# Group norm, forward Fourier transform, blocked Hermitian solve per frequency, inverse transform

A Trainium2 kernel in raw Bass, and a series of changes to it. Each change is traced through the code, then its result is given.

The first block transposes the weights on the tensor engine, forms 25 shift matrices and stores block rows of them in `terms`. The second block normalises `x` by groups and writes its forward transform to `xhat`. A loop of 5 batches then solves 116 frequencies at a time: `form` and `rows` build the matrices in `U`, and for each of 8 row blocks `factor` inverts a 16-column diagonal block on the vector engine, `apply` scales the row, and `part`, `last` and `add` update later rows. The solution goes to `yhat`, and the last block transforms it back and combines it with `x`. Explicit semaphores order the engines, and within the vector engine the `chain` counter orders dependent instructions.

## The inputs

The reference program's inputs, by name, type and shape:

~~~text
x: float32 [32, 128, 32, 32]
L0_conv_weight: float32 [128, 127, 3, 3]
L0_conv_bias: float32 [128]
~~~

## The kernel

This version passes the check below. Parts that the changes do not touch are left out, as marked.

~~~python
import numpy as np
import concourse.bass as bass
from concourse import mybir
from contextlib import ExitStack
F32 = mybir.dt.float32
I32 = mybir.dt.int32
ALU = mybir.AluOpType
ACT = mybir.ActivationFunctionType
AX = mybir.AxisListType
P = 128
NB, C, CI, H = 32, 128, 127, 32
HW = H * H
N = H + 2
BATCHES, QUADS, G = 5, 29, 4
FB = QUADS * G
NF = BATCHES * 2 * FB
B = 16
NP = C // B
COLS = C + NB
HALF = NB // 2
ROWC = 2 * FB
SP_ = 32
GROUPS = [(s, min(3, QUADS - s)) for s in range(0, QUADS, 3)]
NG = len(GROUPS)
SHIFTS = [(a, b) for a in range(-2, 3) for b in range(-2, 3) if (a, b) != (0, 0)] + [(0, 0)]
ND = len(SHIFTS)
TRI = [sum(C - B * r for r in range(p)) for p in range(NP + 1)]
EPS_REL = 1e-5 / CI
K2S = list(range(1, N // 2)) + [0, N // 2]
NK2 = len(K2S)
NFREQ = BATCHES * FB
HC = 3
FT_W = 8 * NK2 + 4 * N + 4 * H + HC * H
CONST_AT, CONST_W = {}, 0
# ... lines 35 to 38 left out
def frequencies():
    f = [(k1, k2) for k2 in list(range(1, N // 2)) for k1 in range(N)]
    f += [(k1, k2) for k2 in (0, N // 2) for k1 in range(N // 2 + 1)]
    return np.array(f).reshape(BATCHES, G, QUADS, 2).transpose(0, 2, 1, 3)
# ... lines 43 to 74 left out
def tables():
# ... lines 76 to 106 left out
    return [np.ascontiguousarray(a, np.float32) for a in (fourier_tables(), coef, epsc, const)]
def spread(ap, axis, n):
    a = ap.unsqueeze(axis)
    shape = list(a.shape)
    shape[axis] = n
    return a.to_broadcast(shape)
def build(nc, x, w, bias, fourier, coef, epsc, const, out):
    ctx = ExitStack()
    with ctx:
        arena = ctx.enter_context(nc.sbuf_tensor("arena", [P, 53100], F32))
        psum = [ctx.enter_context(nc.psum_tensor(f"bank{i}", [P, 512], F32)) for i in range(8)]
        shift_mats = nc.dram_tensor("shift_mats", (ND, C, C), F32).ap()
        xhat = nc.dram_tensor("xhat", (BATCHES, NP, P, 2 * QUADS * HALF), F32).ap()
        yhat = nc.dram_tensor("yhat", (2, NFREQ, NB * C), F32).ap()
        class Carve:
            def __init__(self, at):
                self.at = at
# ... lines 124 to 135 left out
        K = {n: consts[:, a:a + wd] for n, (a, wd) in CONST_AT.items()}
# ... lines 137 to 140 left out
        BASE = keep.at
# ... lines 142 to 150 left out
        with ExitStack() as es:
            sem = lambda n: es.enter_context(nc.semaphore(n))
            s_const, s_w, s_tab, s_wt, s_wt_copied, s_a, s_a_copied = map(
                sem, ["s_const", "s_w", "s_tab", "s_wt", "s_wt_copied", "s_a", "s_a_copied"])
            s_chain, s_diag, s_trace, s_shift, s_ad_out, s_terms, s_zero = map(
                sem, ["s_chain", "s_diag", "s_trace", "s_shift", "s_ad_out", "s_terms", "s_zero"])
            per = 4
            nbank = (ND + per - 1) // per
            with nc.Block() as block:
                @block.sync
                def _(sp):
                    sp.dma_start(w_sb, w).then_inc(s_w, 16)
                    sp.dma_start(consts, const).then_inc(s_const, 16)
                    sp.dma_start(bias_t, bias).then_inc(s_const, 16)
                    sp.dma_start(eps_tab, epsc.rearrange("p (a b) -> p a b", b=ND)).then_inc(s_tab, 16)
                    sp.wait_ge(s_shift, 1)
                    sp.dma_start(shift_mats.rearrange("d i j -> i d j"), shift_sb).then_inc(s_ad_out, 16)
                    sp.wait_ge(s_ad_out, 16)
                    sp.wait_ge(s_zero, 1)
                    for p in range(NP):
                        for ch in range(3):
                            for slot in range(8):
                                sp.dma_start(terms[slot * B:slot * B + B, ch, TRI[p]:TRI[p + 1]],
                                             shift_mats[ch * 8 + slot, B * p:B * p + B, B * p:]).then_inc(s_terms, 16)
                        sp.dma_start(terms[0:B, 3, TRI[p]:TRI[p + 1]],
                                     shift_mats[24, B * p:B * p + B, B * p:]).then_inc(s_terms, 16)
                    sp.wait_ge(s_terms, 16 * NP * ND)
                @block.gpsimd
                def _(pool):
                    pool.memset(terms[:, 3, :], 0.0).then_inc(s_zero, 1)
                @block.tensor
                def _(pe):
                    pe.wait_ge(s_w, 16)
                    pe.wait_ge(s_const, 32)
                    for t in range(9):
                        ins = pe.transpose(psum[t // 4][0:CI, (t % 4) * C:(t % 4) * C + C],
                                           w_sb.rearrange("o (c t) -> o c t", t=9)[:, :, t], K["ident"])
                    ins.then_inc(s_wt, 1)
                    pe.wait_ge(s_wt_copied, 1)
                    for n, (d1, d2) in enumerate(SHIFTS):
                        if n % per == 0 and n // per >= 2:
                            pe.wait_ge(s_a_copied, n // per - 1)
                        pairs = [(a1, a2) for a1 in range(3) for a2 in range(3)
                                 if 0 <= a1 - d1 < 3 and 0 <= a2 - d2 < 3]
                        for m, (a1, a2) in enumerate(pairs):
                            ins = pe.matmul(psum[4 + (n // per) % 2][:, (n % per) * C:(n % per) * C + C],
                                            w_t[0:CI, 3 * a1 + a2, :], w_t[0:CI, 3 * (a1 - d1) + a2 - d2, :],
                                            start=m == 0, stop=m == len(pairs) - 1)
                        if n % per == per - 1 or n == ND - 1:
                            ins.then_inc(s_a, 1)
                    pe.wait_ge(s_diag, 1)
                    pe.matmul(psum[3][:, 0:ND], K["trace"], diag_sum, start=True, stop=True).then_inc(s_trace, 1)
                @block.scalar
                def _(act):
                    act.wait_ge(s_wt, 1)
                    for bank in range(3):
                        n = min(4, 9 - 4 * bank)
                        ins = act.copy(w_t[0:CI, 4 * bank:4 * bank + n, :],
                                       psum[bank][0:CI, 0:n * C].rearrange("p (t c) -> p t c", c=C))
                    ins.then_inc(s_wt_copied, 1)
                    for g in range(nbank):
                        n = min(per, ND - per * g)
                        act.wait_ge(s_a, g + 1)
                        act.copy(shift_sb[:, per * g:per * g + n, :],
                                 psum[4 + g % 2][:, 0:n * C].rearrange("p (t c) -> p t c", c=C)).then_inc(s_a_copied, 1)
                @block.vector
                def _(dve):
                    n = [0]
                    def link(ins):
                        n[0] += 1
                        ins.then_inc(s_chain, 1)
                        dve.wait_ge(s_chain, n[0])
                    ident_d = spread(K["ident"], 1, ND)
                    dve.wait_ge(s_const, 32)
                    dve.wait_ge(s_a_copied, nbank)
                    link(dve.tensor_tensor(diag, shift_sb, ident_d, ALU.mult))
                    dve.tensor_reduce(diag_sum, diag, AX.X, ALU.add).then_inc(s_diag, 1)
                    dve.wait_ge(s_trace, 1)
                    link(dve.tensor_copy(e_d, psum[3][:, 0:ND]))
                    link(dve.tensor_tensor(diag, ident_d, spread(e_d, 2, C), ALU.mult))
                    dve.tensor_tensor(shift_sb, shift_sb, diag, ALU.add).then_inc(s_shift, 1)
                    dve.wait_ge(s_tab, 16)
                    link(dve.tensor_tensor(eps_prod, eps_tab, spread(e_d, 1, BATCHES * QUADS), ALU.mult))
                    dve.tensor_reduce(eps_all, eps_prod, AX.X, ALU.add)
# ... lines 235 to 247 left out
        with ExitStack() as es:
            sem = lambda n: es.enter_context(nc.semaphore(n))
# ... lines 250 to 254 left out
            with nc.Block() as block:
                @block.sync
                def _(sp):
                    for h in range(2):
                        for q in range(4):
                            if h:
                                sp.wait_ge(s_ta, 2 * (4 * q + 4))
                            sp.dma_start(x_half[:, 4 * q:4 * q + 4, :],
                                         x[h * HALF + 4 * q:h * HALF + 4 * q + 4].rearrange("b c n -> c b n")).then_inc(s_x[q], 16)
                        if h == 0:
                            sp.dma_start(tab, fourier).then_inc(s_tab, 16)
                    for h in range(2):
                        sp.wait_ge(s_s2_cp, 3 * (h + 1) * HALF)
                        for p in range(NP):
                            for bt in range(BATCHES):
                                for r in range(2):
                                    src = xs[p * B:p * B + B, r, bt * FB:(bt + 1) * FB, :].rearrange(
                                        "i (g s) b -> i g (s b)", g=G)
                                    dst = xhat[bt, p, :, h * QUADS * HALF:(h + 1) * QUADS * HALF].rearrange(
                                        "(g r i) n -> i g r n", i=B, r=2)[:, :, r, :]
                                    sp.dma_start(dst, src).then_inc(s_stored, 16)
                    sp.wait_ge(s_stored, 16 * NP * BATCHES * 2 * 2)
                @block.scalar
                def _(act):
                    def copy_a(c):
                        if c >= 2:
                            act.wait_ge(s_s1, 3 * (c - 1))
                        for j in range(2):
                            act.wait_ge(s_ta, 2 * c + j + 1)
                            act.copy(x_t[:, c % 2, 4 * j:4 * j + 4, :],
                                     TA[j][:, :].rearrange("p (k c) -> p k c", c=C)).then_inc(s_ta_cp, 1)
                    def copy_1(c):
                        if c >= 2:
                            act.wait_ge(s_tb, 3 * (c - 1))
                        for j in range(3):
                            n = min(3, HW // P - 3 * j)
                            u = 3 * c + j
                            act.wait_ge(s_s1, u + 1)
                            act.copy(along_w[:, c % 2, :, 12 * j:12 * j + 4 * n],
                                     S1[u % 2][:, 0:n * 8 * NK2].rearrange("p (h k) -> p k h", k=2 * NK2)).then_inc(s_s1_cp, 1)
                    for h in range(2):
                        act.wait_ge(s_r0, h + 1)
                        act.activation(y0, r0, ACT.Sqrt).then_inc(s_y0, 1)
                        for b in range(HALF):
                            copy_a(h * HALF + b)
                            if b:
                                copy_1(h * HALF + b - 1)
                        copy_1(h * HALF + HALF - 1)
                @block.tensor
                def _(pe):
# ... lines 305 to 344 left out
                    for h in range(2):
                        pe.wait_ge(s_mv, h + 1)
                        if h:
                            pe.wait_ge(s_s2_cp, 3 * HALF)
                        pe.matmul(psum[6][:, 0:HALF], K["avg"], mv[:, :, 0], start=True, stop=True).then_inc(s_mean, 1)
                        pe.wait_ge(s_sq, h + 1)
                        pe.matmul(psum[7][:, 0:HALF], K["avg"], sq, start=True, stop=True).then_inc(s_vg, 1)
                        pe.wait_ge(s_gn, h + 1)
                        if h == 0:
# ... lines 354 to 365 left out
                def _(dve):
                    cnt = [0]
                    def link(ins):
                        cnt[0] += 1
                        ins.then_inc(s_chain, 1)
                        dve.wait_ge(s_chain, cnt[0])
                    def norm(c):
                        dve.tensor_scalar(x_half[:, c % HALF, :], x_half[:, c % HALF, :], gn_scale[:, c:c + 1],
                                          gn_shift[:, c:c + 1], ALU.mult, ALU.add).then_inc(s_norm, 1)
                    def copy_b(c):
                        if c >= 2:
# ... lines 377 to 396 left out
                    for h in range(2):
# ... lines 398 to 409 left out
                        link(dve.tensor_tensor(sq, sq, sq, ALU.mult))
                        dve.tensor_tensor(sq, sq, mv[:, :, 1], ALU.add).then_inc(s_sq, 1)
                        dve.wait_ge(s_vg, h + 1)
                        link(dve.tensor_scalar(var_g, psum[7][:, 0:HALF], 1e-5, None, ALU.add))
                        dve.reciprocal(r0, var_g).then_inc(s_r0, 1)
                        dve.wait_ge(s_r0, h + 1)
                        dve.wait_ge(s_y0, h + 1)
# ... lines 417 to 420 left out
                        dve.scalar_tensor_tensor(gn_shift[:, hs], psum[6][:, 0:HALF], -1.0, gn_scale[:, hs],
                                                 ALU.mult, ALU.mult).then_inc(s_gn, 1)
                        dve.wait_ge(s_gn, h + 1)
                        if h:
# ... lines 425 to 436 left out
        U = a(QUADS, NP, COLS)
# ... lines 438 to 444 left out
        ce = a(32, SP_)
        dt = a(B, SP_)
        R = a(B, 2, B)
        prod = a(2, B * 2 * B)
        E = prod.rearrange("p a (b c) -> p (a b) c", c=32)
        ys = bdl.rearrange("p a b c -> p (a b c)")[:, 0:4 * C].rearrange("p (a r c) -> p a r c", a=2, r=2)
        eps_b = a(QUADS)
        rd, root, inv_root, half_rd = a(B), a(B), a(B), a(B)
        q3 = a(3, B)
        scale_tri = a(B, B)
        print("floats used", a.at)
        D_AT = COLS - B
        M_PASSES = [(0, 1), (1, 4), (4, 8)]
        NM = QUADS * len(M_PASSES)
        NJP = (NP - 2) * NG
        def k_of(p, g):
            return p * NG + g
        def col_of(p, k):
            lo = B * (p - 1)
            return Uf[:, :, lo:lo + (COLS - B) * k].rearrange("p s (q c) -> p s q c", c=COLS - B)[:, :, :, 0:B]
        def rhs_cols():
            lo = C - B
            return Uf[:, :, lo:lo + (COLS - B) * NP].rearrange("p s (q c) -> p s q c", c=COLS - B)[:, :, :, 0:NB]
        sem_names = ["coef_in", "phase_made", "m_done", "m_copied", "rhs_in", "rhs_set", "zeroed", "ident_set",
                     "turned_l", "turned_p", "turned_r", "bdl_im", "bdl_re", "bdp_im", "bdp_re", "bdr_im", "bdr_re",
                     "part_done", "part_copied", "last_done", "added", "chain", "d0_read", "cd_made", "u_done",
                     "u_copied", "y_done", "y_copied", "eps_set", "y_out0", "y_out1"]
        with ExitStack() as es:
            S = {n: es.enter_context(nc.semaphore(n)) for n in sem_names}
            nums = [v.num for v in S.values()]
            assert max(nums) - min(nums) == len(nums) - 1
            with nc.Fori(0, BATCHES) as bt:
                with nc.Block() as block:
                    @block.sync
                    def _(sp):
                        sp.dma_start(coef_t, coef[bass.ds(bt, 1), :, :].rearrange(
                            "a p (s n) -> p (a s) n", n=32)).then_inc(S["coef_in"], 16)
                        for p in range(NP):
                            if p:
                                sp.wait_ge(S["rhs_set"], p)
                            sp.dma_start(rhs, xhat[bass.ds(bt, 1), p, :, :].rearrange(
                                "a p (h s b) -> p (a h) s b", h=2, s=QUADS)).then_inc(S["rhs_in"], 16)
                        for s in range(QUADS):
                            sp.wait_ge(S["y_copied"], s + 1)
                            for r in range(2):
                                rows = yhat[r].rearrange("(a g s) (b c) -> a g s b c", a=BATCHES, g=G, c=C)
                                sp.dma_start(rows[bass.ds(bt, 1), :, s].rearrange("a g b c -> (a g) b c"),
                                             ys[:, s % 2, r, :]).then_inc(S[f"y_out{s % 2}"], 16)
                        sp.wait_ge(S["y_out0"], 32 * ((QUADS + 1) // 2))
                        sp.wait_ge(S["y_out1"], 32 * (QUADS // 2))
                    @block.gpsimd
                    def _(pool):
                        def phases(m):
                            for s in range(QUADS):
                                k = m * QUADS + s
                                if k >= 2:
                                    pool.wait_ge(S["m_done"], k - 1)
                                pool.tensor_tensor(phase[:, k % 2, :, :].rearrange("p a (b c) -> p (a b) c", c=B),
                                                   spread(coef_t[:, s, :], 2, B), spread(K["eye"], 1, 32),
                                                   ALU.mult).then_inc(S["phase_made"], 1)
                        def set_rhs(p):
                            pool.wait_ge(S["rhs_in"], 16 * (p + 1))
                            for hh in range(2):
                                lo = C - B * (p + 1) + hh * HALF
                                ins = pool.tensor_copy(U[:, :, p, lo:lo + HALF], rhs[:, hh, :, :])
                            ins.then_inc(S["rhs_set"], 1)
                        def set_ident(p):
                            pool.tensor_copy(U[:, :, p, D_AT:], spread(K["eblock"], 1, QUADS)).then_inc(S["ident_set"], 1)
                        pool.wait_ge(S["coef_in"], 16)
                        phases(0)
                        pool.memset(U[:, :, 1:, C:D_AT], 0.0).then_inc(S["zeroed"], 1)
                        pool.wait_ge(S["d0_read"], 1)
                        set_ident(0)
                        set_rhs(0)
                        set_rhs(1)
                        phases(1)
                        for p in range(1, NP):
                            for g, (s, n) in enumerate(GROUPS):
                                j = k_of(p - 1, g)
                                pool.wait_ge(S["u_copied"], j + 1)
                                if j >= 2:
                                    pool.wait_ge(S["last_done"], j - 1)
                                v = bdl[:, j % 2, 0:n, :].rearrange("p s (g r m) -> p s g r m", g=G, r=2)
                                pool.tensor_tensor(v[:, :, :, 0, :], spread(U[:, s:s + n, p - 1, 0:B], 2, G),
                                                   spread(spread(K["ngroup"], 1, n), 3, B), ALU.mult).then_inc(S["bdl_re"], 1)
                            pool.wait_ge(S["added"], p * NG)
                            set_ident(p)
                            if p == 1:
                                phases(2)
                            if p + 1 == NP:
                                continue
                            set_rhs(p + 1)
                            k = p
                            for g, (s, n) in enumerate(GROUPS):
                                j = k_of(p - 1, g)
                                if j >= 2:
                                    pool.wait_ge(S["part_done"], j - 1)
                                v = bdp[j % 2][:, 0:n * k * P].rearrange("p (s q g r m) -> p s q g r m", s=n, q=k, g=G, r=2)
                                for t in range(n):
# ... lines 544 to 547 left out
                        for s in range(QUADS):
                            if s % 3 == 0:
                                pool.wait_ge(S["u_copied"], k_of(NP - 1, s // 3) + 1)
                            if s < 2:
                                pool.wait_ge(S["part_done"], NJP)
                            else:
                                pool.wait_ge(S["y_done"], s - 1)
                            v = bdp[s % 2][:, 0:NP * 2 * P].rearrange("p (q r g m) -> p q r g m", q=NP, r=2, g=G)
                            pool.tensor_tensor(v[:, :, 0, :, :], spread(rhs_cols()[:, s], 2, G),
                                               spread(spread(K["group"], 1, NP), 3, NB), ALU.mult).then_inc(S["bdr_re"], 1)
                    @block.tensor
                    def _(pe):
                        def form(m):
                            lo, hi = TRI[M_PASSES[m][0]], TRI[M_PASSES[m][1]]
                            for s in range(QUADS):
                                k = m * QUADS + s
                                pe.wait_ge(S["phase_made"], k + 1)
                                if k >= 2:
                                    pe.wait_ge(S["m_copied"], k - 1)
                                for ch in range(4):
                                    ins = pe.matmul(psum[6 + k % 2][:, 0:hi - lo], phase[:, k % 2, ch, :],
                                                    terms[:, ch, lo:hi], start=ch == 0, stop=ch == 3)
                                ins.then_inc(S["m_done"], 1)
                        def apply(p, g):
# ... lines 572 to 574 left out
                            if k >= 2:
                                pe.wait_ge(S["u_copied"], k - 1)
                            for t in range(n):
                                ins = pe.matmul(psum[k % 2][:, t * COLS:(t + 1) * COLS], cd[:, k % 2, t, :],
                                                U[:, s + t, p, :], start=True, stop=True)
                            ins.then_inc(S["u_done"], 1)
                        def turn_last(p, g):
                            s, n = GROUPS[g]
                            j = k_of(p - 1, g)
                            pe.wait_ge(S["u_copied"], j + 1)
                            if j >= 1:
                                pe.wait_ge(S["bdl_im"], j)
                            pe.matmul(psum[4][:, 0:n * B], K["turn"], U[:, s:s + n, p - 1, 0:B],
                                      start=True, stop=True).then_inc(S["turned_l"], 1)
                        def last(p, g):
                            s, n = GROUPS[g]
# ... lines 591 to 599 left out
                        def turn_part(p, g):
# ... lines 601 to 604 left out
                            pe.matmul(psum[5][:, 0:n * (p - 1) * B], K["turn"], col_of(p, p - 1)[:, s:s + n],
                                      start=True, stop=True).then_inc(S["turned_p"], 1)
                        def part(p, g):
                            s, n = GROUPS[g]
                            j = k_of(p - 2, g)
                            pe.wait_ge(S["bdp_im"], j + 1)
                            pe.wait_ge(S["bdp_re"], j + 1)
                            bank = psum[6 + (NM + j) % 2]
                            if j >= 2:
                                pe.wait_ge(S["part_copied"], j - 1)
                            else:
                                pe.wait_ge(S["m_copied"], NM - 1 + j)
                            w_ = COLS - B
                            for t in range(n):
                                for q in range(p - 2, -1, -1):
                                    skip = B * (p - q - 1)
                                    pe.matmul(bank[:, t * w_:t * w_ + COLS - skip],
                                              bdp[j % 2][:, (t * (p - 1) + q) * P:(t * (p - 1) + q + 1) * P],
                                              U[:, s + t, q, skip:], start=q == p - 2, stop=False)
                                pe.matmul(bank[:, t * w_:t * w_ + B], K["ident"], U[:, s + t, p, D_AT:],
                                          start=False, stop=False)
                                ins = pe.matmul(bank[:, t * w_ + B:t * w_ + COLS - B * p], K["ident"],
                                                U[:, s + t, p, 0:D_AT - B * p], start=False, stop=True)
                            ins.then_inc(S["part_done"], 1)
                        form(0)
                        form(1)
                        for p in range(NP):
                            if p == 0:
                                pe.wait_ge(S["rhs_set"], 1)
                            if p == 1:
                                pe.wait_ge(S["zeroed"], 1)
                            pe.wait_ge(S["ident_set"], p + 1)
                            for i in range(NG + 3):
                                if i < NG:
# ... lines 639 to 656 left out
                        def turn_rhs(s):
                            pe.wait_ge(S["u_copied"], k_of(NP - 1, s // 3) + 1)
                            if s >= 2:
                                pe.wait_ge(S["bdr_im"], s - 1)
# ... lines 661 to 663 left out
                            pe.matmul(psum[4 + s % 2][:, 0:NP * NB], K["turn"], rhs_cols()[:, s],
                                      start=True, stop=True).then_inc(S["turned_r"], 1)
                        pe.wait_ge(S["part_copied"], NJP)
                        turn_rhs(0)
                        for s in range(QUADS):
                            if s + 1 < QUADS:
                                turn_rhs(s + 1)
                            pe.wait_ge(S["bdr_im"], s + 1)
                            pe.wait_ge(S["bdr_re"], s + 1)
                            if s >= 2:
                                pe.wait_ge(S["y_copied"], s - 1)
                            v = bdp[s % 2][:, 0:NP * 2 * P].rearrange("p (q r m) -> p q r m", q=NP, r=2)
                            for r in range(2):
                                for q in range(NP - 1, -1, -1):
                                    ins = pe.matmul(psum[6 + s % 2][:, r * C:r * C + B * (q + 1)], v[:, q, r, :],
                                                    U[:, s, q, D_AT - B * q:], start=q == NP - 1, stop=q == 0)
                            ins.then_inc(S["y_done"], 1)
                    @block.scalar
                    def _(act):
                        def rows(m):
                            r0, r1 = M_PASSES[m]
                            for s in range(QUADS):
                                k = m * QUADS + s
                                act.wait_ge(S["m_done"], k + 1)
                                for p in range(r0, r1):
                                    lo = TRI[p] - TRI[r0]
                                    ins = act.copy(U[:, s, p, D_AT:], psum[6 + k % 2][:, lo:lo + B])
                                    if p < NP - 1:
                                        ins = act.copy(U[:, s, p, 0:C - B * (p + 1)],
                                                       psum[6 + k % 2][:, lo + B:lo + C - B * p])
                                ins.then_inc(S["m_copied"], 1)
                        rows(0)
                        rows(1)
                        for p in range(NP):
                            for g, (s, n) in enumerate(GROUPS):
                                k = k_of(p, g)
                                act.wait_ge(S["u_done"], k + 1)
                                act.copy(U[:, s:s + n, p, :], psum[k % 2][:, 0:n * COLS].rearrange(
                                    "p (s c) -> p s c", c=COLS)).then_inc(S["u_copied"], 1)
                            if p == 0:
                                rows(2)
                            if p + 2 >= NP:
                                continue
                            def im_part(g):
                                s, n = GROUPS[g]
                                j = k_of(p, g)
                                act.wait_ge(S["turned_p"], j + 1)
                                if j >= 2:
# ... lines 712 to 717 left out
                                ins.then_inc(S["bdp_im"], 1)
                            im_part(0)
                            for g, (s, n) in enumerate(GROUPS):
                                if g + 1 < NG:
                                    im_part(g + 1)
                                j = k_of(p, g)
                                act.wait_ge(S["part_done"], j + 1)
                                w_ = COLS - B
                                ps = psum[6 + (NM + j) % 2][:, 0:n * w_].rearrange("p (s c) -> p s c", c=w_)
                                act.copy(U[:, s:s + n, p + 2, D_AT:], ps[:, :, 0:B])
                                act.copy(U[:, s:s + n, p + 2, 0:C], ps[:, :, B:w_]).then_inc(S["part_copied"], 1)
                        act.wait_ge(S["eps_set"], 1)
                        for s in range(QUADS):
                            act.wait_ge(S["y_done"], s + 1)
                            if s >= 2:
                                act.wait_ge(S[f"y_out{s % 2}"], 32 * (s // 2))
                            act.activation(ys[:, s % 2, :, :].rearrange("p a b -> p (a b)"), psum[6 + s % 2][:, 0:2 * C],
                                           ACT.Copy, scale=eps_b[:, s:s + 1]).then_inc(S["y_copied"], 1)
                    @block.vector
                    def _(dve):
                        cnt = [0]
                        def link(ins):
                            cnt[0] += 1
                            ins.then_inc(S["chain"], 1)
                            dve.wait_ge(S["chain"], cnt[0])
                        def factor():
                            link(dve.transpose(R.rearrange("p a b c -> p (a b c)"), dt.rearrange("p a b -> p (a b)")))
                            for j in range(B):
                                n = B - 1 - j
                                link(dve.reciprocal(rd[:, j:j + 1], R[:, j, 0, j:j + 1]))
                                if n:
                                    dve.tensor_scalar(q3[:, 1:3, 0:n], R[:, j, :, j + 1:], rd[:, j:j + 1], -1.0, ALU.mult, ALU.mult)
                                    link(dve.tensor_scalar(q3[:, 0, 0:n], R[:, j, 1, j + 1:], rd[:, j:j + 1], None, ALU.mult))
                                link(dve.tensor_copy(R[:, j, :, j:], unit[:, :, 0:B - j]))
                                if n:
                                    pr = [prod[:, h, 0:B * 2 * n].rearrange("p (k r i) -> p k r i", k=B, r=2) for h in range(2)]
                                    for h in range(2):
                                        ins = dve.tensor_tensor(pr[h], spread(spread(R[:, :, h, j], 2, 2), 3, n),
                                                                spread(q3[:, 1 - h:3 - h, 0:n], 1, B), ALU.mult)
                                    link(ins)
                                    link(dve.tensor_tensor(R[:, :, :, j + 1:], R[:, :, :, j + 1:], pr[0], ALU.add))
                                    link(dve.tensor_tensor(R[:, :, :, j + 1:], R[:, :, :, j + 1:], pr[1], ALU.add))
                            dve.tensor_scalar(half_rd, rd, 0.5, None, ALU.mult)
                            link(dve.tensor_scalar(root.bitcast(I32), rd.bitcast(I32), 1, None, ALU.arith_shift_right))
                            link(dve.tensor_scalar(root.bitcast(I32), root.bitcast(I32), float(0x1FBD1DF5), None, ALU.add))
                            for _ in range(3):
                                link(dve.reciprocal(inv_root, root))
                                link(dve.tensor_tensor(inv_root, inv_root, half_rd, ALU.mult))
                                link(dve.scalar_tensor_tensor(root, root, 0.5, inv_root, ALU.mult, ALU.add))
                            link(dve.tensor_tensor(scale_tri, K["tri"].rearrange("p (k m) -> p k m", k=B), spread(root, 1, B), ALU.mult))
                            Ev = E.rearrange("p (r m) (t i) -> p r i m t", r=2, t=2)
                            for ro, ti, h, sign in ((0, 0, 0, 1.0), (1, 0, 1, 1.0), (0, 1, 1, -1.0), (1, 1, 0, 1.0)):
                                ins = dve.scalar_tensor_tensor(Ev[:, ro, :, :, ti], R[:, :, h, :], sign, scale_tri, ALU.mult, ALU.mult)
                            link(ins)
                            link(dve.transpose(ce.rearrange("p a b -> p (a b)"), E.rearrange("p a b -> p (a b)")))
                        def c_diag(p, g):
                            s, n = GROUPS[g]
# ... lines 775 to 777 left out
                            dve.tensor_tensor(
                                cd[:, k % 2, 0:n, :].rearrange("p s (g m) -> p s g m", g=G),
                                spread(ce[:, :, s:s + n].rearrange("p m s -> p s m"), 2, G),
                                spread(spread(K["group"], 1, n), 3, 32), ALU.mult).then_inc(S["cd_made"], 1)
                        def im_last(p, g):
                            s, n = GROUPS[g]
# ... lines 784 to 788 left out
                            dve.tensor_tensor(v[:, :, :, 1, :],
                                              spread(psum[4][:, 0:n * B].rearrange("p (s m) -> p s m", m=B), 2, G),
                                              spread(spread(K["group"], 1, n), 3, B), ALU.mult).then_inc(S["bdl_im"], 1)
                        def add(p, g):
                            s, n = GROUPS[g]
                            j = k_of(p - 1, g)
                            dve.wait_ge(S["last_done"], j + 1)
                            ps = psum[2 + j % 2][:, 0:n * COLS].rearrange("p (s c) -> p s c", c=COLS)
                            dve.tensor_tensor(dt[:, :, s:s + n], ps[:, :, 0:B].rearrange("p s c -> p c s"),
                                              U[:, s:s + n, p, D_AT:].rearrange("p s c -> p c s"), ALU.add)
                            dve.tensor_tensor(U[:, s:s + n, p, 0:D_AT], ps[:, :, B:], U[:, s:s + n, p, 0:D_AT],
                                              ALU.add).then_inc(S["added"], 1)
                        dve.tensor_copy(eps_b, eps_all[:, bass.ds(bt * QUADS, QUADS)]).then_inc(S["eps_set"], 1)
                        dve.tensor_copy(dt[:, :, QUADS:], spread(K["eblock"], 2, SP_ - QUADS))
                        dve.wait_ge(S["m_copied"], QUADS)
                        dve.tensor_copy(dt[:, :, 0:QUADS], U[:, :, 0, D_AT:].rearrange("p s c -> p c s")).then_inc(S["d0_read"], 1)
                        dve.wait_ge(S["d0_read"], 1)
                        factor()
                        for p in range(NP):
                            if p == 0:
                                dve.wait_ge(S["rhs_set"], 2)
                                dve.wait_ge(S["zeroed"], 1)
                                dve.wait_ge(S["m_copied"], 2 * QUADS)
                            elif p + 1 < NP:
                                dve.wait_ge(S["part_copied"], p * NG)
                            for i in range(NG + 4):
                                if i < NG:
# ... lines 816 to 818 left out
                                if p + 1 < NP and 0 <= i - 4 < NG:
                                    add(p + 1, i - 4)
                            if p + 1 < NP:
                                dve.wait_ge(S["added"], (p + 1) * NG)
                                factor()
                        for s in range(QUADS):
# ... lines 825 to 830 left out
                            dve.tensor_tensor(v[:, :, 1, :, :],
                                              spread(psum[4 + s % 2][:, 0:NP * NB].rearrange("p (q m) -> p q m", m=NB), 2, G),
                                              spread(spread(K["group"], 1, NP), 3, NB), ALU.mult).then_inc(S["bdr_im"], 1)
                nc.all_engine_barrier(sems_to_clear=range(min(nums), max(nums) + 1))
        a = Carve(BASE)
# ... lines 836 to 838 left out
        BQ = 4
        y_t = a(2, NK2, BQ * C)
        along_h = a(2, H, 2 * NK2)
        NHC = (H + HC - 1) // HC
# ... lines 843 to 847 left out
        CW = HC * NK2 * 2
        UNITS = [(0, 4), (4, 8), (8, NHC)]
        with ExitStack() as es:
            sem = lambda n: es.enter_context(nc.semaphore(n))
# ... lines 852 to 858 left out
            with nc.Block() as block:
                @block.sync
                def _(sp):
                    sp.wait_ge(s_zero, 1)
                    for q in range(NB // BQ):
                        if q >= 2:
                            sp.wait_ge(s_s1, 3 * (q - 1) * BQ)
                        cols = slice(q * BQ * C, (q + 1) * BQ * C)
                        for r in range(2):
                            sp.dma_start(y_t[r * N:(r + 1) * N, q % 2, 0:NK2 - 2, :],
                                         yhat[r, 0:inner, cols].rearrange("(k n) c -> n k c", n=N)).then_inc(s_yl[q % 2], 16)
                            sp.dma_start(y_t[r * N:r * N + N // 2 + 1, q % 2, NK2 - 2:, :],
                                         yhat[r, inner:, cols].rearrange("(k n) c -> n k c", k=2)).then_inc(s_yl[q % 2], 16)
                        if q == 0:
                            sp.dma_start(tab, fourier).then_inc(s_tab, 16)
                        for b in range(BQ * q, BQ * q + BQ):
                            if b >= 4:
                                sp.wait_ge(s_lin, b - 3)
                            sp.dma_start(x_in[:, b % 4, :], x[b]).then_inc(s_xin[b % 4], 16)
                @block.scalar
                def _(act):
                    def copy_1(b):
                        if b >= 2:
                            act.wait_ge(s_tb, 3 * (b - 1))
                        for j in range(3):
                            u = 3 * b + j
                            act.wait_ge(s_s1, u + 1)
                            act.copy(along_h[:, b % 2, :, 12 * j:12 * j + 12],
                                     S1[u % 2][:, 0:12 * H].rearrange("p (k h) -> p h k", h=H)).then_inc(s_s1_cp, 1)
                    act.wait_ge(s_aff, 1)
                    for b in range(NB):
                        copy_1(b)
                        act.wait_ge(s_xin[b % 4], 16 * (b // 4 + 1))
                        if b >= 4:
                            act.wait_ge(s_out[b % 4], 16 * (b // 4))
                        act.activation(res[:, b % 4, :], x_in[:, b % 4, :], ACT.Identity,
                                       scale=gs1[:, b:b + 1], bias=gs2[:, b:b + 1]).then_inc(s_lin, 1)
# ... lines 896 to 941 left out
                def _(dve):
                    dve.memset(y_t[0:2 * N, :, NK2 - 2:, :], 0.0).then_inc(s_zero, 1)
                    dve.tensor_scalar(gs1, gn_scale, -1.0, 1.0, ALU.mult, ALU.add)
                    dve.tensor_scalar(gs2, gn_shift, -1.0, bias_t, ALU.mult, ALU.add).then_inc(s_aff, 1)
                    for it in range(1, NB + 2):
                        b = it - 1
# ... lines 948 to 970 left out
                @block.gpsimd
                def _(pool):
                    for b in range(NB):
                        pool.wait_ge(s_s2_cp, 3 * b + 3)
                        pool.dma_start(out[b], res[:, b % 4, :]).then_inc(s_out[b % 4], 16)
                    for i in range(4):
                        pool.wait_ge(s_out[i], 16 * (NB // 4))
def kernel(**inputs):
    import numpy as _np
# ... lines 980 to 990 left out
    args = [nc.dram_tensor(k, v.shape, _mybir.dt.from_np(v.dtype), kind="ExternalInput").ap() for k, v in arrays.items()]
    out = nc.dram_tensor("out", (NB, C, HW), _mybir.dt.float32, kind="ExternalOutput").ap()
# ... lines 993 to 996 left out
~~~

## The check

Each version is built for the chip and then run in the instruction-level simulator with its race detector on. The run must end, and the outputs must be finite and agree with the reference within bounds. A version can fail by a data race (a PSUM bank conflict among them), a semaphore race, a deadlock, NaN or inf, wrong values, a read of memory that it has not written, or a refusal by the build. The simulator fills memory that was never written with NaN and refuses most reads of bytes that still belong to an earlier tile.

## Change 1, to the kernel above

~~~diff
--- before.py
+++ after.py
@@ -724,8 +724,7 @@
                                 act.wait_ge(S["part_done"], j + 1)
                                 w_ = COLS - B
                                 ps = psum[6 + (NM + j) % 2][:, 0:n * w_].rearrange("p (s c) -> p s c", c=w_)
-                                act.copy(U[:, s:s + n, p + 2, D_AT:], ps[:, :, 0:B])
-                                act.copy(U[:, s:s + n, p + 2, 0:C], ps[:, :, B:w_]).then_inc(S["part_copied"], 1)
+                                act.copy(U[:, s:s + n, p + 2, 0:w_], ps).then_inc(S["part_copied"], 1)
                         act.wait_ge(S["eps_set"], 1)
                         for s in range(QUADS):
                             act.wait_ge(S["y_done"], s + 1)
~~~

In the scalar engine's loop over `part_done`, one copy of `ps` into `U[:, s:s + n, p + 2, 0:w_]` replaces two copies, into `D_AT:` and `0:C`. Two things are to be checked: whether each column block of `ps` lands in the columns of `U` where `add` and later readers expect it, and whether `U[:, :, p + 2, C:D_AT]` still holds what `add` must accumulate onto.

`part` leaves `ps` ordered as diagonal block, then trailing columns: it adds `U[:, s + t, p, D_AT:]` into bank columns 0:16 and `U[:, s + t, p, 0:D_AT - B * p]` from column 16 on. The new copy keeps that order, so the diagonal block lands in `U` columns 0:16 and each trailing block 16 columns too far right. Columns 144:160 (`D_AT:`) keep the raw block that `rows` wrote, and `add` builds `dt` from it.

`zeroed` cleared `C:D_AT`, 128:144, because `add` accumulates `ps[:, :, B:]` over 0:144. The copy fills those 16 columns with bank columns 128:144, so the second place fails too.

Row 2 is the first one misplaced. Its columns 0:16, taken into `bdl` as its coupling to row 3, come from its own diagonal block. Elimination then subtracts a product of that size from row 3's `dt`, which is no longer positive definite. A pivot of -0.5 gives `rd` = -2.0; `arith_shift_right` makes its bits 0xE0000000, and adding 0x1FBD1DF5 gives an all-ones exponent with a nonzero mantissa. `root`, in the arena, becomes NaN.

Verdict: it produces NaN or inf.

Result: the version produced NaN or inf.

~~~text
NonfiniteError: arena has 250 nan elements, 12.20703125%
~~~

## Change 2, to the kernel above

~~~diff
--- before.py
+++ after.py
@@ -169,12 +169,11 @@
                     sp.wait_ge(s_zero, 1)
                     for p in range(NP):
                         for ch in range(3):
-                            for slot in range(8):
-                                sp.dma_start(terms[slot * B:slot * B + B, ch, TRI[p]:TRI[p + 1]],
-                                             shift_mats[ch * 8 + slot, B * p:B * p + B, B * p:]).then_inc(s_terms, 16)
+                            sp.dma_start(terms[:, ch, TRI[p]:TRI[p + 1]],
+                                         shift_mats[ch * 8:ch * 8 + 8, B * p:B * p + B, B * p:]).then_inc(s_terms, 16)
                         sp.dma_start(terms[0:B, 3, TRI[p]:TRI[p + 1]],
                                      shift_mats[24, B * p:B * p + B, B * p:]).then_inc(s_terms, 16)
-                    sp.wait_ge(s_terms, 16 * NP * ND)
+                    sp.wait_ge(s_terms, 16 * NP * 4)
                 @block.gpsimd
                 def _(pool):
                     pool.memset(terms[:, 3, :], 0.0).then_inc(s_zero, 1)
~~~

Eight DMAs of `B` partitions each, filling one channel of `terms`, become a single DMA over all 128 partitions from eight consecutive matrices of `shift_mats`. Two things are to be checked: whether the three-dimensional source and the two-dimensional destination `terms[:, ch, TRI[p]:TRI[p + 1]]` pair their elements in the same order, and whether the final wait on `s_terms` equals the sum of all its increments.

The source `shift_mats[ch * 8:ch * 8 + 8, B * p:B * p + B, B * p:]` has shape 8 by 16 by 128 - 16p. The destination has 128 partitions and `TRI[p + 1] - TRI[p]` columns, which is `C - B * p`, again 128 - 16p. Both sides end in the same run length, and 8 times 16 is 128 rows. Row i of matrix `ch * 8 + slot` is therefore row 16 · slot + i of the walk. That is the partition that `slot * B:slot * B + B` gave it. The SBUF side steps partitions in its first dimension only; the extra dimension lies on the DRAM side.

Each p now issues three wide DMAs and the one for matrix 24, so four, each adding 16. Over `NP` = 8 that is 512, and the wait asks for `16 * NP * 4` = 512. It passes only with every DMA complete.

The other orders stand: `s_ad_out` at 16 precedes every read of `shift_mats`, and `s_zero` precedes the write into channel 3.

Verdict: it passes the check.

Result: the version passed the check.

## Change 3, on top of change 2

~~~diff
--- before.py
+++ after.py
@@ -451,8 +451,9 @@
         rd, root, inv_root, half_rd = a(B), a(B), a(B), a(B)
         q3 = a(3, B)
         scale_tri = a(B, B)
+        col = a(2, B)
         print("floats used", a.at)
-        D_AT = COLS - B
+        IW = COLS - B
         M_PASSES = [(0, 1), (1, 4), (4, 8)]
         NM = QUADS * len(M_PASSES)
         NJP = (NP - 2) * NG
@@ -504,14 +505,14 @@
                         def set_rhs(p):
                             pool.wait_ge(S["rhs_in"], 16 * (p + 1))
                             for hh in range(2):
-                                lo = C - B * (p + 1) + hh * HALF
+                                lo = C - B * p + hh * HALF
                                 ins = pool.tensor_copy(U[:, :, p, lo:lo + HALF], rhs[:, hh, :, :])
                             ins.then_inc(S["rhs_set"], 1)
                         def set_ident(p):
-                            pool.tensor_copy(U[:, :, p, D_AT:], spread(K["eblock"], 1, QUADS)).then_inc(S["ident_set"], 1)
+                            pool.tensor_copy(U[:, :, p, 0:B], spread(K["eblock"], 1, QUADS)).then_inc(S["ident_set"], 1)
                         pool.wait_ge(S["coef_in"], 16)
                         phases(0)
-                        pool.memset(U[:, :, 1:, C:D_AT], 0.0).then_inc(S["zeroed"], 1)
+                        pool.memset(U[:, :, 1:, IW:], 0.0).then_inc(S["zeroed"], 1)
                         pool.wait_ge(S["d0_read"], 1)
                         set_ident(0)
                         set_rhs(0)
@@ -620,10 +621,8 @@
                                     pe.matmul(bank[:, t * w_:t * w_ + COLS - skip],
                                               bdp[j % 2][:, (t * (p - 1) + q) * P:(t * (p - 1) + q + 1) * P],
                                               U[:, s + t, q, skip:], start=q == p - 2, stop=False)
-                                pe.matmul(bank[:, t * w_:t * w_ + B], K["ident"], U[:, s + t, p, D_AT:],
-                                          start=False, stop=False)
-                                ins = pe.matmul(bank[:, t * w_ + B:t * w_ + COLS - B * p], K["ident"],
-                                                U[:, s + t, p, 0:D_AT - B * p], start=False, stop=True)
+                                ins = pe.matmul(bank[:, t * w_:t * w_ + COLS - B * p], K["ident"],
+                                                U[:, s + t, p, 0:COLS - B * p], start=False, stop=True)
                             ins.then_inc(S["part_done"], 1)
                         form(0)
                         form(1)
@@ -675,7 +674,7 @@
                             for r in range(2):
                                 for q in range(NP - 1, -1, -1):
                                     ins = pe.matmul(psum[6 + s % 2][:, r * C:r * C + B * (q + 1)], v[:, q, r, :],
-                                                    U[:, s, q, D_AT - B * q:], start=q == NP - 1, stop=q == 0)
+                                                    U[:, s, q, IW - B * q:], start=q == NP - 1, stop=q == 0)
                             ins.then_inc(S["y_done"], 1)
                     @block.scalar
                     def _(act):
@@ -686,10 +685,7 @@
                                 act.wait_ge(S["m_done"], k + 1)
                                 for p in range(r0, r1):
                                     lo = TRI[p] - TRI[r0]
-                                    ins = act.copy(U[:, s, p, D_AT:], psum[6 + k % 2][:, lo:lo + B])
-                                    if p < NP - 1:
-                                        ins = act.copy(U[:, s, p, 0:C - B * (p + 1)],
-                                                       psum[6 + k % 2][:, lo + B:lo + C - B * p])
+                                    ins = act.copy(U[:, s, p, 0:C - B * p], psum[6 + k % 2][:, lo:lo + C - B * p])
                                 ins.then_inc(S["m_copied"], 1)
                         rows(0)
                         rows(1)
@@ -697,8 +693,9 @@
                             for g, (s, n) in enumerate(GROUPS):
                                 k = k_of(p, g)
                                 act.wait_ge(S["u_done"], k + 1)
-                                act.copy(U[:, s:s + n, p, :], psum[k % 2][:, 0:n * COLS].rearrange(
-                                    "p (s c) -> p s c", c=COLS)).then_inc(S["u_copied"], 1)
+                                ps = psum[k % 2][:, 0:n * COLS].rearrange("p (s c) -> p s c", c=COLS)
+                                act.copy(U[:, s:s + n, p, 0:IW], ps[:, :, B:])
+                                act.copy(U[:, s:s + n, p, IW:], ps[:, :, 0:B]).then_inc(S["u_copied"], 1)
                             if p == 0:
                                 rows(2)
                             if p + 2 >= NP:
@@ -723,8 +720,7 @@
                                 act.wait_ge(S["part_done"], j + 1)
                                 w_ = COLS - B
                                 ps = psum[6 + (NM + j) % 2][:, 0:n * w_].rearrange("p (s c) -> p s c", c=w_)
-                                act.copy(U[:, s:s + n, p + 2, D_AT:], ps[:, :, 0:B])
-                                act.copy(U[:, s:s + n, p + 2, 0:C], ps[:, :, B:w_]).then_inc(S["part_copied"], 1)
+                                act.copy(U[:, s:s + n, p + 2, 0:w_], ps).then_inc(S["part_copied"], 1)
                         act.wait_ge(S["eps_set"], 1)
                         for s in range(QUADS):
                             act.wait_ge(S["y_done"], s + 1)
@@ -794,13 +790,13 @@
                             dve.wait_ge(S["last_done"], j + 1)
                             ps = psum[2 + j % 2][:, 0:n * COLS].rearrange("p (s c) -> p s c", c=COLS)
                             dve.tensor_tensor(dt[:, :, s:s + n], ps[:, :, 0:B].rearrange("p s c -> p c s"),
-                                              U[:, s:s + n, p, D_AT:].rearrange("p s c -> p c s"), ALU.add)
-                            dve.tensor_tensor(U[:, s:s + n, p, 0:D_AT], ps[:, :, B:], U[:, s:s + n, p, 0:D_AT],
+                                              U[:, s:s + n, p, 0:B].rearrange("p s c -> p c s"), ALU.add)
+                            dve.tensor_tensor(U[:, s:s + n, p, B:], ps[:, :, B:], U[:, s:s + n, p, B:],
                                               ALU.add).then_inc(S["added"], 1)
                         dve.tensor_copy(eps_b, eps_all[:, bass.ds(bt * QUADS, QUADS)]).then_inc(S["eps_set"], 1)
                         dve.tensor_copy(dt[:, :, QUADS:], spread(K["eblock"], 2, SP_ - QUADS))
                         dve.wait_ge(S["m_copied"], QUADS)
-                        dve.tensor_copy(dt[:, :, 0:QUADS], U[:, :, 0, D_AT:].rearrange("p s c -> p c s")).then_inc(S["d0_read"], 1)
+                        dve.tensor_copy(dt[:, :, 0:QUADS], U[:, :, 0, 0:B].rearrange("p s c -> p c s")).then_inc(S["d0_read"], 1)
                         dve.wait_ge(S["d0_read"], 1)
                         factor()
                         for p in range(NP):
~~~

Rows of `U` now hold the diagonal or identity block in their first `B` columns until the `u_copied` copies rotate it to `IW:`, and a tile `col` is allocated. Two things are to be checked: whether every access of `U` uses the column order current at its time, and whether `zeroed`, `set_rhs`, `rows` and `part_copied` together fill every column that `add` and `apply` read.

Before `apply`, row p holds its diagonal or identity block in 0:16, M columns up to 128 - 16p, then 32 right-hand columns from `lo = C - B * p`. `rows`, `set_ident`, `set_rhs`, the identity matmul in `part`, the `part_copied` copy, `add` and `d0_read` all use this order. The `u_copied` copies move product columns 16:160 to 0:144 and 0:16 to `IW:`. The increment sits on the second, and the Trainium skill (PSUM — Partial Sum Buffer) gives ScalarE a strict FIFO queue. `turn_last`, `col_of`, `rhs_cols` and `IW - B * q:` read the rotated order: `rhs_cols` starts at 112 - 16q, 16 below `lo`.

Row 0 is filled by 0:128 and 128:160. Row 1 has 0:112, 112:144 and zeros in 144:160. From row 2 on, `part_copied` writes 0:144, all of which the q = p - 2 matmul starts, and `zeroed` supplies the rest. The vector engine waits on `m_copied`, `rhs_set`, `zeroed` and `part_copied` before the matching `add`; the tensor engine waits on `ident_set`, which follows `added` from row 1 on, and for row 0 also on `rhs_set`. `col` is carved last and has no access.

Verdict: it passes the check.

Result: the version passed the check.

## Change 4, on top of change 3

~~~diff
--- before.py
+++ after.py
@@ -735,23 +735,40 @@
                             cnt[0] += 1
                             ins.then_inc(S["chain"], 1)
                             dve.wait_ge(S["chain"], cnt[0])
+                        def mark(ins):
+                            cnt[0] += 1
+                            ins.then_inc(S["chain"], 1)
+                            return cnt[0]
+                        def await_(count):
+                            dve.wait_ge(S["chain"], count)
                         def factor():
                             link(dve.transpose(R.rearrange("p a b c -> p (a b c)"), dt.rearrange("p a b -> p (a b)")))
+                            link(dve.tensor_copy(col, R[:, 0, :, :]))
                             for j in range(B):
                                 n = B - 1 - j
-                                link(dve.reciprocal(rd[:, j:j + 1], R[:, j, 0, j:j + 1]))
-                                if n:
-                                    dve.tensor_scalar(q3[:, 1:3, 0:n], R[:, j, :, j + 1:], rd[:, j:j + 1], -1.0, ALU.mult, ALU.mult)
-                                    link(dve.tensor_scalar(q3[:, 0, 0:n], R[:, j, 1, j + 1:], rd[:, j:j + 1], None, ALU.mult))
-                                link(dve.tensor_copy(R[:, j, :, j:], unit[:, :, 0:B - j]))
-                                if n:
-                                    pr = [prod[:, h, 0:B * 2 * n].rearrange("p (k r i) -> p k r i", k=B, r=2) for h in range(2)]
-                                    for h in range(2):
-                                        ins = dve.tensor_tensor(pr[h], spread(spread(R[:, :, h, j], 2, 2), 3, n),
-                                                                spread(q3[:, 1 - h:3 - h, 0:n], 1, B), ALU.mult)
-                                    link(ins)
-                                    link(dve.tensor_tensor(R[:, :, :, j + 1:], R[:, :, :, j + 1:], pr[0], ALU.add))
-                                    link(dve.tensor_tensor(R[:, :, :, j + 1:], R[:, :, :, j + 1:], pr[1], ALU.add))
+                                c_rd = mark(dve.reciprocal(rd[:, j:j + 1], col[:, 0, j:j + 1]))
+                                if n == 0:
+                                    await_(c_add)
+                                    c_unit = mark(dve.tensor_copy(R[:, j, :, j:], unit[:, :, 0:B - j]))
+                                    await_(c_unit)
+                                    continue
+                                await_(c_rd)
+                                dve.tensor_scalar(q3[:, 1:3, 0:n], col[:, :, j + 1:], rd[:, j:j + 1], -1.0, ALU.mult, ALU.mult)
+                                dve.tensor_scalar(q3[:, 0, 0:n], col[:, 1, j + 1:], rd[:, j:j + 1], None, ALU.mult)
+                                c_unit = mark(dve.tensor_copy(R[:, j, :, j:], unit[:, :, 0:B - j]))
+                                await_(c_unit)
+                                pr = [prod[:, h, 0:B * 2 * n].rearrange("p (k r i) -> p k r i", k=B, r=2) for h in range(2)]
+                                c_pr = [mark(dve.tensor_tensor(pr[h], spread(spread(R[:, :, h, j], 2, 2), 3, n),
+                                                               spread(q3[:, 1 - h:3 - h, 0:n], 1, B), ALU.mult))
+                                        for h in range(2)]
+                                await_(c_pr[0])
+                                c_col = mark(dve.tensor_tensor(col[:, :, j + 1:], R[:, j + 1, :, j + 1:], pr[0][:, j + 1], ALU.add))
+                                await_(c_col)
+                                c_add = mark(dve.tensor_tensor(R[:, :, :, j + 1:], R[:, :, :, j + 1:], pr[0], ALU.add))
+                                c_col = mark(dve.tensor_tensor(col[:, :, j + 1:], col[:, :, j + 1:], pr[1][:, j + 1], ALU.add))
+                                await_(c_add)
+                                c_add = mark(dve.tensor_tensor(R[:, :, :, j + 1:], R[:, :, :, j + 1:], pr[1], ALU.add))
+                                await_(c_col)
                             dve.tensor_scalar(half_rd, rd, 0.5, None, ALU.mult)
                             link(dve.tensor_scalar(root.bitcast(I32), rd.bitcast(I32), 1, None, ALU.arith_shift_right))
                             link(dve.tensor_scalar(root.bitcast(I32), root.bitcast(I32), float(0x1FBD1DF5), None, ALU.add))
~~~

`factor` keeps the next pivot row in `col`, replaces most `link` calls with `mark` and `await_`, and awaits `c_add` before the last unit copy. Two things are to be checked: whether `col` is complete and equals the updated row of `R` whenever the reciprocal and `q3` read it, and whether each unit copy into `R[:, j, :, j:]` follows completion of the previous step's second `c_add`.

In the first `factor` the two `link` calls reach count 2, and each step below j = 15 makes eight marks: `c_rd` 3 + 8j, `c_unit` 4 + 8j, products 5 and 6 + 8j, `c_col` 7 + 8j, `c_add` 8 + 8j, then the second `c_col` 9 + 8j and second `c_add` 10 + 8j. The first `c_col` reads row j + 1 of `R` and is awaited before any `c_add` overwrites that row; this wait also covers `pr[1]`. `col` thus receives the same two products as the row. `await_(c_col)` at 9 + 8j stands before the next reciprocal, and `q3` comes later still.

For steps 1 to 14, `await_(c_rd)` precedes the unit copy. It asks for one more than the preceding second `c_add`, with nothing marked beyond the reciprocal, so that add has finished. At j = 15, `await_(c_add)` asks for 122, the last add's mark. The reciprocal, 123, is behind it in a queue that the Trainium skill (PSUM — Partial Sum Buffer) calls strict FIFO. The last copy follows the add.

Verdict: it passes the check.

Result: the version passed the check.

## Change 5, on top of change 3

~~~diff
--- before.py
+++ after.py
@@ -735,23 +735,40 @@
                             cnt[0] += 1
                             ins.then_inc(S["chain"], 1)
                             dve.wait_ge(S["chain"], cnt[0])
+                        def mark(ins):
+                            cnt[0] += 1
+                            ins.then_inc(S["chain"], 1)
+                            return cnt[0]
+                        def await_(count):
+                            dve.wait_ge(S["chain"], count)
                         def factor():
                             link(dve.transpose(R.rearrange("p a b c -> p (a b c)"), dt.rearrange("p a b -> p (a b)")))
+                            link(dve.tensor_copy(col, R[:, 0, :, :]))
                             for j in range(B):
                                 n = B - 1 - j
-                                link(dve.reciprocal(rd[:, j:j + 1], R[:, j, 0, j:j + 1]))
-                                if n:
-                                    dve.tensor_scalar(q3[:, 1:3, 0:n], R[:, j, :, j + 1:], rd[:, j:j + 1], -1.0, ALU.mult, ALU.mult)
-                                    link(dve.tensor_scalar(q3[:, 0, 0:n], R[:, j, 1, j + 1:], rd[:, j:j + 1], None, ALU.mult))
-                                link(dve.tensor_copy(R[:, j, :, j:], unit[:, :, 0:B - j]))
-                                if n:
-                                    pr = [prod[:, h, 0:B * 2 * n].rearrange("p (k r i) -> p k r i", k=B, r=2) for h in range(2)]
-                                    for h in range(2):
-                                        ins = dve.tensor_tensor(pr[h], spread(spread(R[:, :, h, j], 2, 2), 3, n),
-                                                                spread(q3[:, 1 - h:3 - h, 0:n], 1, B), ALU.mult)
-                                    link(ins)
-                                    link(dve.tensor_tensor(R[:, :, :, j + 1:], R[:, :, :, j + 1:], pr[0], ALU.add))
-                                    link(dve.tensor_tensor(R[:, :, :, j + 1:], R[:, :, :, j + 1:], pr[1], ALU.add))
+                                c_rd = mark(dve.reciprocal(rd[:, j:j + 1], col[:, 0, j:j + 1]))
+                                c_unit = mark(dve.tensor_copy(R[:, j, :, j:], unit[:, :, 0:B - j]))
+                                if n == 0:
+                                    await_(c_unit)
+                                    continue
+                                await_(c_rd)
+                                dve.tensor_scalar(q3[:, 1:3, 0:n], col[:, :, j + 1:], rd[:, j:j + 1], -1.0, ALU.mult, ALU.mult)
+                                c_q = mark(dve.tensor_scalar(q3[:, 0, 0:n], col[:, 1, j + 1:], rd[:, j:j + 1], None, ALU.mult))
+                                await_(c_q)
+                                pr = [prod[:, h, 0:B * 2 * n].rearrange("p (k r i) -> p k r i", k=B, r=2) for h in range(2)]
+                                c_pr = [mark(dve.tensor_tensor(pr[h], spread(spread(R[:, :, h, j], 2, 2), 3, n),
+                                                               spread(q3[:, 1 - h:3 - h, 0:n], 1, B), ALU.mult))
+                                        for h in range(2)]
+                                await_(c_pr[0])
+                                c_col = mark(dve.tensor_tensor(col[:, :, j + 1:], R[:, j + 1, :, j + 1:], pr[0][:, j + 1], ALU.add))
+                                await_(c_col)
+                                c_add = mark(dve.tensor_tensor(R[:, :, :, j + 1:], R[:, :, :, j + 1:], pr[0], ALU.add))
+                                c_col = mark(dve.tensor_tensor(col[:, :, j + 1:], col[:, :, j + 1:], pr[1][:, j + 1], ALU.add))
+                                await_(c_add)
+                                c_add = mark(dve.tensor_tensor(R[:, :, :, j + 1:], R[:, :, :, j + 1:], pr[1], ALU.add))
+                                await_(c_col)
+                                if j + 1 == B - 1:
+                                    await_(c_add)
                             dve.tensor_scalar(half_rd, rd, 0.5, None, ALU.mult)
                             link(dve.tensor_scalar(root.bitcast(I32), rd.bitcast(I32), 1, None, ALU.arith_shift_right))
                             link(dve.tensor_scalar(root.bitcast(I32), root.bitcast(I32), float(0x1FBD1DF5), None, ALU.add))
~~~

`factor` takes its pivots from `col`, issues the unit copy directly after the reciprocal, and orders later steps with `mark` and `await_`. Two things are to be checked: whether awaiting `c_q` covers the unit copy and both `q3` writes before the products read them, and whether at every `j` the preceding step's second `c_add` has completed before the unit copy writes `R[:, j, :, j:]`.

In step 0 of the first `factor` the marks are `c_rd` 3, `c_unit` 4 and `c_q` 5. When `await_(c_q)` asks for 5, no later mark has been issued, so the unit copy has counted. The unmarked write of `q3[:, 1:3, 0:n]` stands between the unit copy and the marked `q3` write. The products, 6 and 7, are issued after the wait, so the first place holds.

Step 0 ends with the first `c_col` 8, `c_add` 9, second `c_col` 10 and second `c_add` 11. Mark 11 belongs to the add that writes `R[:, :, :, 1:]`, 16 rows of 2 by 15 elements. The last wait of the step is `await_(c_col)`, for 10, and `if j + 1 == B - 1` is true only at j = 14.

Step 1 issues the reciprocal, 12, and straight after it the copy into `R[:, 1, :, 1:]`, 2 by 15 elements inside the add's region. `await_(c_rd)` comes only after that copy. No wait for 11 separates the two writes, so they race on row 1 of `R` in the arena.

Verdict: it fails with a data race.

Result: the version failed with a data race.

~~~text
RaceCondition: Single-core race (core 0)
WRITE(arena) without proper synchronization with prior op WRITE(arena) which is DVE instruction #394, but this WRITE is only synchronized with DVE instructions through #393.
Prior Instruction I-8603 : DVE TensorTensor wait:S[chain]>=9 out=[dt.float32@arena_set+51035:[[53100, 128], [16, 32], [1, 15]]] in=[dt.float32@arena_set+51035:[[53100, 128], [16, 32], [1, 15]], dt.float32@arena_set+52058:[[53100, 128], [1, 480]]] op=AluOpType.add  update:S[chain]++1
Current Instruction I-8606 : DVE TensorCopy out=[dt.float32@arena_set+51067:[[53100, 128], [16, 2], [1, 15]]] in=[dt.float32@arena_set+552:[[53100, 128], [16, 2], [1, 15]]]  update:S[chain]++1
~~~
